# A change to a kernel

A Trainium2 kernel in raw Bass. Each change is traced through the code before it is run; then its result is given, and at the end why.

## The inputs

The reference program's inputs, by name, type and shape:

~~~text
x: float32 [8, 512, 32, 32]
L0_conv_in_w: float32 [512, 512]
L0_conv_in_b: float32 [512]
L0_conv_c1_w: float32 [256, 256]
L0_conv_c1_b: float32 [256]
L0_conv_c2_w: float32 [256, 256, 2, 2]
L0_conv_c2_b: float32 [256]
L0_conv_c3_w: float32 [256, 256, 2, 2]
L0_conv_c3_b: float32 [256]
L0_conv_out_w: float32 [512, 256]
L0_conv_out_b: float32 [512]
L0_conv_xw1: float32 [40, 256]
L0_conv_dtw1: float32 [256, 8]
L0_conv_dtb1: float32 [256]
L0_conv_Al1: float32 [256, 16]
L0_conv_Dv1: float32 [256]
L0_conv_g1: float32 [256]
L0_conv_be1: float32 [256]
L0_conv_xw2: float32 [40, 256]
L0_conv_dtw2: float32 [256, 8]
L0_conv_dtb2: float32 [256]
L0_conv_Al2: float32 [256, 16]
L0_conv_Dv2: float32 [256]
L0_conv_g2: float32 [256]
L0_conv_be2: float32 [256]
L0_conv_xw3: float32 [40, 256]
L0_conv_dtw3: float32 [256, 8]
L0_conv_dtb3: float32 [256]
L0_conv_Al3: float32 [256, 16]
L0_conv_Dv3: float32 [256]
L0_conv_g3: float32 [256]
L0_conv_be3: float32 [256]
L1_conv_qkv_w: float32 [1536, 512]
L1_conv_h_pos: float32 [32, 1, 512]
L1_conv_w_pos: float32 [1, 32, 512]
L2_conv_dw_w: float32 [512, 1, 3, 3]
L2_conv_dw_b: float32 [512]
L2_conv_ln_g: float32 [512]
L2_conv_ln_b: float32 [512]
L2_conv_off_w: float32 [512, 288]
L2_conv_off_b: float32 [288]
L2_conv_mask_w: float32 [512, 144]
L2_conv_mask_b: float32 [144]
L2_conv_in_w: float32 [512, 512]
L2_conv_in_b: float32 [512]
L2_conv_out_w: float32 [512, 512]
L2_conv_out_b: float32 [512]
~~~

## The kernel

This version passes the check below. Parts that the changes do not touch are left out, as marked.

~~~python
from contextlib import ExitStack
import numpy as np
import concourse.bass as bass
from concourse import mybir
ALU = mybir.AluOpType
ACT = mybir.ActivationFunctionType
AX = mybir.AxisListType
F32 = mybir.dt.float32
BF16 = mybir.dt.bfloat16
I32 = mybir.dt.int32
U32 = mybir.dt.uint32
P = 128
NB, C, H, W = 8, 512, 32, 32
N = H * W
CT = C // P
NH = N // 2
PT = N // P
EPS_GN, EPS_LN = 1e-5, 1e-5
DI, DT = 256, 2
NS, RDT = 16, 8
BC = 2 * NS
KX = BC + RDT
LEN = {1: N, 2: N // 4, 3: N // 16}
HEADS, HD = 8, C // 8
G, CG, KP = 16, C // 16, 9
TW = W + 1
PW = W + 2
NOFF, NMSK = G * KP * 2, G * KP
ITERS, EPS_T, EPS_D = 20, 1e-12, 1e-12
# ... lines 30 to 37 left out
COLS = {}
def _columns():
    at = 0
# ... lines 41 to 49 left out
class Order:
    def __init__(self, eng, sem):
        self.eng, self.sem, self.n = eng, sem, 0
# ... lines 53 to 56 left out
    def wait(self, n=None):
        self.eng.wait_ge(self.sem, self.n if n is None else n)
    def step(self, ins):
        self.mark(ins)
        self.wait()
# ... lines 62 to 133 left out
class Spread:
    def __init__(self, bd, dve, steps):
        self.bg, self.dve, self.steps, self.at = bd.bg, dve, steps, 0
        self.first = self.bg.begun if self.bg else 0
    def __call__(self):
        if self.bg:
            self.at += 1
            goal = self.first + (self.bg.target - self.first) * self.at // self.steps
            while self.bg.begun < goal:
                self.bg.weigh(self.dve)
    def end(self):
        if self.bg:
            self.bg.rest(self.dve)
# ... lines 147 to 153 left out
        self.chunks = NS // self.nn
# ... lines 155 to 167 left out
class Builder:
# ... lines 169 to 177 left out
    def sem(self, name):
        s = self.held.enter_context(self.nc.semaphore(f"{name}_{self.stage}"))
        self.sems.append(s)
        return s
# ... lines 182 to 200 left out
    def sb(self, ctx, name, shape, dt=F32):
        return ctx.enter_context(self.nc.sbuf_tensor(f"{name}_{self.stage}", shape, dt))
    def background(self, block, units, first=None, then=None):
# ... lines 204 to 225 left out
    def col(self, name, i=0, n=1):
        at = COLS[name][0]
        return self.cols[:, at + i:at + i + n]
    def constants(self, ctx):
        nc, io = self.nc, self.io
        self.PS = ctx.enter_context(nc.psum_tensor("PS", [P, 8, 512], F32))
        self.cols = self.sb(ctx, "cols", [P, NCOL])
        self.ident = self.sb(ctx, "ident", [P, P])
# ... lines 234 to 250 left out
        self.X = self.sb(ctx, "X", [P, CT, N])
        loaded, made = self.sem("const_loaded"), self.sem("const_made")
        vorder, a_made, a_signed = self.sem("const_order"), self.sem("A_made"), self.sem("A_signed")
        X, cols = self.X, self.cols
# ... lines 255 to 289 left out
    def group_norm(self, ctx, tag, XN, sync=None, first=None):
        nc, X, PS = self.nc, self.X, self.PS
# ... lines 292 to 297 left out
        var_ready, sd_ready, order_s = self.sem(f"gn_var{tag}"), self.sem(f"gn_sd{tag}"), self.sem(f"gn_order{tag}")
        with nc.Block() as block:
            self.background(block, SHARE["norm" + tag], first=sync)
            @block.vector
            def _(dve):
                o = Order(dve, order_s)
                spread = Spread(self, dve, 2)
# ... lines 305 to 340 left out
    def layer0(self, b, first=False):
        nc, PS, X = self.nc, self.PS, self.X
        with ExitStack() as ctx:
# ... lines 344 to 371 left out
            gated, proj, added = self.sem("gated"), self.sem("l0_proj"), self.sem("l0_added")
            with nc.Block() as block:
                self.background(block, SHARE["out"])
                @block.vector
                def _(dve):
# ... lines 377 to 379 left out
                    spread = Spread(self, dve, 2 * CT)
                    for g in range(2 * CT):
                        dve.wait_ge(proj, g + 1)
                        x = X[:, g // 2, (g % 2) * NH:(g % 2 + 1) * NH]
                        nc.vector.scalar_tensor_tensor(out=x, in0=PS[:, g, :], scalar=self.col("out_b", g // 2),
                                                       in1=x, op0=ALU.add, op1=ALU.add).then_inc(added, 1)
# ... lines 386 to 397 left out
    def l0_convs(self, ctx, b, gate, f, w_out, xw, dtw, first):
        nc, io, PS, X = self.nc, self.io, self.PS, self.X
# ... lines 400 to 404 left out
        XN = self.sb(ctx, "XN0", [P, CT, N])
        x_loaded, win_loaded, w_loaded = self.sem("x_loaded"), self.sem("win_loaded"), self.sem("l0_w_loaded")
        conv_done, conv_out = self.sem("conv_done"), self.sem("conv_out")
# ... lines 408 to 413 left out
        def first_loads(sp):
            for t in range(CT):
                sp.dma_start(X[:, t, :], src[:, t, :]).then_inc(x_loaded, 16)
# ... lines 417 to 419 left out
        self.group_norm(ctx, "0", XN, sync=first_loads, first=lambda dve: dve.wait_ge(x_loaded, 16 * CT))
# ... lines 421 to 424 left out
        with nc.Block() as block:
# ... lines 426 to 430 left out
            def _(pe):
                pe.wait_ge(win_loaded, 16)
                for n, (kind, co, h) in enumerate(groups):
# ... lines 434 to 437 left out
                    half = slice(h * NH, (h + 1) * NH)
# ... lines 439 to 456 left out
            def _(act):
                for n, (kind, co, h) in enumerate(groups):
                    act.wait_ge(conv_done, n + 1)
                    half = slice(h * NH, (h + 1) * NH)
                    if kind == "in" and co < DT:
                        dst, fn, bias = xin[:, co, half], ACT.Identity, self.col("in_b", co)
                    elif kind == "in":
                        dst, fn, bias = gate[:, co - DT, half], ACT.Silu, self.col("in_b", co)
                    elif kind == "c1":
                        dst, fn, bias = f[1][:, co, half], ACT.Identity, self.col("c1_b", co)
                    else:
                        i = 2 if kind == "c2" else 3
                        dst, fn, bias = f[i][:, co, :], ACT.Identity, self.col(f"{kind}_b", co)
                    nc.scalar.activation(dst, PS[:, n % 8, 0:dst.shape[-1]], fn, bias=bias).then_inc(conv_out, 1)
                act.wait_ge(conv_out, len(groups))
    def l0_steps(self, passes, xw, dtw, ebufs, rbufs, qb):
        nc, PS = self.nc, self.PS
        names = "xd_done xd_out lead_out left_out mid_out dt_done sp_in sp_out steps_order"
        xd_done, xd_out, lead_out, left_out, mid_out, dt_done, sp_in, sp_out, order_s = [self.sem(n) for n in names.split()]
        before = [sum(p.halves for p in passes[:i]) for i in range(len(passes) + 1)]
        with nc.Block() as block:
            self.background(block, SHARE["steps"])
            @block.tensor
            def _(pe):
                def rows(i):
# ... lines 482 to 504 left out
            def _(act):
# ... lines 506 to 515 left out
                for i, p in enumerate(passes):
                    if i + 1 < len(passes):
                        copy(i + 1)
                    for t in range(DT):
# ... lines 520 to 525 left out
                        bias = self.col(f"dtb{p.wi}", t)
                        nc.scalar.activation(p.banked(e), u, ACT.Abs, bias=bias).then_inc(sp_in, 1)
                        nc.scalar.activation(p.banked(r), u, ACT.Relu, bias=bias).then_inc(sp_in, 1)
                        act.wait_ge(sp_in, 3 * j + 1)
                        nc.scalar.activation(e[:, 0:p.L], e[:, 0:p.L], ACT.Exp, scale=-1.0).then_inc(sp_in, 1)
                    act.wait_ge(left_out, before[i + 1])
                    nc.scalar.activation(p.bc[BC:2 * BC, :], p.xd[BC:2 * BC, :], ACT.Copy).then_inc(mid_out, 1)
            @block.vector
            def _(dve):
                o = Order(dve, order_s)
                spread = Spread(self, dve, len(passes))
                for i, p in enumerate(passes):
# ... lines 538 to 550 left out
                    for c in LOG1P[-2::-1]:
                        first = o.n - DT
                        for t in range(DT):
                            o.wait(first + t + 1)
                            o.mark(nc.vector.scalar_tensor_tensor(out=q[t], in0=q[t], scalar=c, in1=e[t],
                                                                  op0=ALU.add, op1=ALU.mult))
                    first = o.n - DT
                    for t in range(DT):
                        o.wait(first + t + 1)
                        o.mark(nc.vector.tensor_tensor(p.delta[:, t, :], q[t], r[t], ALU.add))
                    first = o.n - DT
                    for t in range(DT):
                        o.wait(first + t + 1)
# ... lines 564 to 572 left out
    def l0_recurrence(self, passes, dA, dB, hs, hc, Bs, Cs):
        nc, PS = self.nc, self.PS
        names = "bc_done bc_out da_ready scanned hc_ready y_done y_kept gaps_zero weighed rec_order"
        bc_done, bc_out, da_ready, scanned, hc_ready, y_done, y_kept, gaps_zero, weighed, order_s = [self.sem(n) for n in names.split()]
        chunks = [(p, c) for p in passes for c in range(p.chunks)]
        tiles = [(ci, p, c, t) for ci, (p, c) in enumerate(chunks) for t in range(DT)]
# ... lines 579 to 586 left out
        with nc.Block() as block:
# ... lines 588 to 622 left out
            def _(act):
                def copies(ci):
                    for which, dst in ((0, Bs), (1, Cs)):
# ... lines 626 to 630 left out
                        nc.scalar.activation(dst[ci % 2][:].rearrange("p (i f) -> p i f", i=2),
                                             PS[:, 2 * which:2 * which + 2, :], ACT.Copy).then_inc(bc_out, 1)
                copies(0)
                for k, (ci, p, c, t) in enumerate(tiles):
# ... lines 635 to 638 left out
                    for j in range(p.nn):
                        n = c * p.nn + j
                        ins = nc.scalar.activation(p.body(dA[k % 3])[:, j, :], p.delta[:, t, :], ACT.Exp,
                                                   scale=self.A[:, p.w, t * NS + n:t * NS + n + 1])
# ... lines 643 to 646 left out
            def _(dve):
                o = Order(dve, order_s)
                spread = Spread(self, dve, len(runs))
# ... lines 650 to 677 left out
                for u, (k, ci, p, c, t, d) in enumerate(runs):
# ... lines 679 to 694 left out
                    nc.vector.tensor_tensor_scan(h_, a_, b_, 0.0, ALU.mult, ALU.add).then_inc(scanned, 1)
                    if u:
                        multiply(u - 1)
                    if c == 0 and t == 1 and d == 0 and p is not passes[0]:
                        keep(passes[passes.index(p) - 1])
                    spread()
# ... lines 701 to 703 left out
                spread.end()
    def l0_norms(self, ctx, passes, acc):
        nc, PS = self.nc, self.PS
        sqs = [[self.sb(ctx, f"lsq{i}{t}", [P, N]) for t in range(DT)] for i in range(2)]
        rsb = [self.sb(ctx, f"lrs{i}", [P, N]) for i in range(2)]
        names = "y_mean y_cent y_sq y_var y_ln rs_ready y_fin norms_order"
        mean_done, cent, sq_ready, var_done, ln_ready, rs_ready, fin, order_s = [self.sem(n) for n in names.split()]
        items = [(p, d) for p in passes for d in range(len(p.dirs))]
        count = len(items)
        with nc.Block() as block:
# ... lines 714 to 740 left out
            def _(act):
# ... lines 742 to 750 left out
                for n, (p, d) in enumerate(items):
# ... lines 752 to 756 left out
                    nc.scalar.activation(p.banked(rsb[n % 2]),
                                         PS[:, 4 * (n % 2) + 2:4 * (n % 2) + 2 + p.halves, 0:p.hl], ACT.Ln,
                                         bias=self.eps[:, 0:1]).then_inc(ln_ready, 1)
                    act.wait_ge(ln_ready, n + 1)
                    nc.scalar.activation(rsb[n % 2][:, 0:p.L], rsb[n % 2][:, 0:p.L], ACT.Exp, scale=-0.5)\
                        .then_inc(rs_ready, 1)
            @block.vector
            def _(dve):
                o = Order(dve, order_s)
                spread = Spread(self, dve, count)
# ... lines 767 to 771 left out
                        nc.vector.tensor_tensor(yt, yt, PS[:, 4 * (n % 2):4 * (n % 2) + p.halves, 0:p.hl],
                                                ALU.subtract).then_inc(cent, 1)
                centre(0)
                for n, (p, d) in enumerate(items):
                    if n + 1 < count:
                        centre(n + 1)
                    dve.wait_ge(rs_ready, n + 1)
                    a = acc[p.fi]
                    fresh = p.tag != "1b" and d == 0
                    for t in range(DT):
                        yt = p.y[d][:, t, :]
                        nc.vector.tensor_tensor(yt, yt, rsb[n % 2][:, 0:p.L], ALU.mult).then_inc(fin, 1)
                    for t in range(DT):
                        yt = p.y[d][:, t, :]
                        dve.wait_ge(fin, DT * n + t + 1)
                        o.mark(nc.vector.tensor_scalar(a[:, t, :] if fresh else yt, yt, self.col(f"g{p.wi}", t),
                                                       self.col(f"be{p.wi}", t), ALU.mult, ALU.add))
                    if not fresh:
                        first = o.n - DT
                        for t in range(DT):
                            o.wait(first + t + 1)
                            o.mark(nc.vector.tensor_tensor(a[:, t, :], a[:, t, :], p.y[d][:, t, :], ALU.add))
                    if p.tag in ("2", "1b") and d == len(p.dirs) - 1:
                        o.wait()
                        side = {1: W, 2: W // 2}[p.fi]
                        for t in range(DT):
                            for r in range(2):
                                fine = a[:, t, :].rearrange("p (h a w c) -> p h a w c", a=2, c=2,
                                                            w=side // 2)[:, :, r]
                                low = acc[p.fi + 1][:, t, :].rearrange("p (h w c) -> p h w c", w=side // 2, c=1)\
                                    .to_broadcast([P, side // 2, side // 2, 2])
                                o.mark(nc.vector.tensor_tensor(fine, fine, low, ALU.add))
                    spread()
                o.wait()
                spread.end()
    def layer1(self):
        nc, io, PS, X = self.nc, self.io, self.PS, self.X
        with ExitStack() as ctx:
            XN = self.sb(ctx, "XN1", [P, CT, N])
            wq = self.sb(ctx, "wqkv", [P, CT, 3 * C])
# ... lines 812 to 842 stand in the diff
                def _(pe):
                    def quarter(hp, r):
                        if r == 0 and hp:
                            pe.wait_ge(k_out, 2 * hp)
                        elif r in (1, 2):
                            pe.wait_ge(q_out, 2 * hp + r)
                        elif r == 3:
                            pe.wait_ge(k_out, 2 * hp + 1)
                        at = (r // 2) * C + hp * P
                        for k in range(CT):
                            mm = nc.tensor.matmul(PS[:, 7, :], wq[:, k, at:at + P],
# ... lines 854 to 892 stand in the diff
                            mm = nc.tensor.matmul(PS[:, m, :], XN[:, k, m * P:(m + 1) * P], wq[:, k, 2 * C:3 * C],
                                                  start=(k == 0), stop=(k == CT - 1))
                        mm.then_inc(v_done, 1)
# ... lines 896 to 964 stand in the diff
                        k3 = kk[hp % 2][:, half * NH:(half + 1) * NH].rearrange("p (h w) -> p h w", w=W)
                        hpos = self.col("h_pos", hp * H + half * rows, rows).rearrange("p (h a) -> p h a", a=1)\
                            .to_broadcast([P, rows, W])
                        wpos = self.col("w_pos", hp * W, W).rearrange("p (a w) -> p a w", a=1)\
                            .to_broadcast([P, rows, W])
# ... lines 970 to 1010 stand in the diff
    def l2_prepare_in(self, ctx, b, finish):
        nc, io, PS, X = self.nc, self.io, self.PS, self.X
        idx, wts = self.idx, self.wts
        w_loaded, x_kept = self.sem("l2_w_loaded"), self.sem("x_kept")
        w_in = self.sb(ctx, "w_in2", [P, CT, C])
        w_om = self.sb(ctx, "w_om", [P, CT, NOFF + NMSK])
        xp = [self.sb(ctx, f"xp{i}", [P, C]) for i in range(4)]
        x1 = self.sb(ctx, "x1", [P, CT, N])
        sqs = self.sb(ctx, "sq", [P, 2, N])
        sq = [sqs[:, i, :] for i in range(2)]
        sd = self.sb(ctx, "sd", [P, N])
        rs = self.sb(ctx, "rs", [P, N])
        XN = self.sb(ctx, "XN2", [P, CT, N])
        def load(sp):
            for dst, src in ((w_in[:], io["in_w2"]), (w_om[:, :, 0:NOFF], io["off_w"]),
                             (w_om[:, :, NOFF:], io["mask_w"])):
                sp.dma_start(dst, src[:]).then_inc(w_loaded, 16)
            sp.dma_start(io["keep"][bass.ds(b, 1)].rearrange("a p t f -> p (a t) f"), X[:]).then_inc(x_kept, 16)
        self.group_norm(ctx, "2", XN, sync=load)
        names = ("xp_done xp_ready dw_ready mean2_done cent2 sq2_ready var2_done sd2_ready norm2 gelu_out "
                 "om_done om_ready e2_in e2_out l2_order").split()
        (xp_done, xp_ready, dw_ready, mean_done, cent, sq_ready, var_done, sd_ready, normed, gelu_out,
         om_done, om_ready, e_in, e_out, order_s) = [self.sem(n) for n in names]
        stored = [self.sem(f"table_stored{i}") for i in range(4)]
        om = self.sb(ctx, "om", [P, PT, NOFF + NMSK])
        pos = self.sb(ctx, "pos", [P, PT * NOFF])
        flo = self.sb(ctx, "flo", [P, PT * NOFF])
        tmp = self.sb(ctx, "tmp", [P, PT * NOFF])
        ints = self.sb(ctx, "ints", [P, PT * NOFF], I32)
        mx = self.sb(ctx, "mx", [P, PT * G])
        if finish:
            dc = XN[:].rearrange("p t f -> p (t f)").rearrange("p (m c) -> p m c", m=PT)
            dcnT = x1
            w_out = sqs[:].rearrange("p i f -> p (i f)").rearrange("p (k c) -> p k c", k=CT)
            names = "dcn_loaded l2_wo_loaded x_back dcn_turned dcn_out l2_proj l2_added"
            d_loaded, wo_loaded, x_back, d_turned, d_out, p_done, p_added = [self.sem(n) for n in names.split()]
        table = io["tables"][bass.ds(b % SLOTS, 1)].rearrange("s (y x g) (k c) -> (s y) x g k c", y=TW, x=TW, k=4)
        low = om[:].rearrange("p m f -> p (m f)")[:, PT * NMSK:2 * PT * NMSK]
        rowf = om[:].rearrange("p m f -> p (m f)")[:, 0:PT * NMSK]
        with nc.Block() as block:
            def store(sp):
# ... lines 1052 to 1063 left out
                if finish:
                    sp.dma_start(X[:], io["keep"][bass.ds(b - 1, 1)].rearrange("a p t f -> p (a t) f"))\
# ... lines 1066 to 1073 left out
            self.background(block, SHARE["prepare"], first=store)
            @block.tensor
            def _(pe):
                pe.wait_ge(w_loaded, 16 * 3)
                for m in range(PT):
# ... lines 1079 to 1081 left out
                    for k in range(CT):
                        mm = nc.tensor.matmul(PS[:, m % 4, :], XN[:, k, m * P:(m + 1) * P],
# ... lines 1084 to 1086 left out
                for h in range(2):
                    for t in range(CT):
                        mm = nc.tensor.matmul(PS[:, 4 + h, :], self.mean512[:], x1[:, t, h * NH:(h + 1) * NH],
                                              start=(t == 0), stop=(t == CT - 1))
                mm.then_inc(mean_done, 1)
                for t in range(CT):
                    pe.wait_ge(sq_ready, t + 1)
                    for h in range(2):
                        mm = nc.tensor.matmul(PS[:, 6 + h, :], self.mean512[:], sq[t % 2][:, h * NH:(h + 1) * NH],
# ... lines 1096 to 1107 left out
            def _(act):
                for m in range(PT):
# ... lines 1110 to 1112 left out
                    nc.scalar.activation(xp[m % 4][:], PS[:, m % 4, :], ACT.Copy).then_inc(xp_ready, 1)
# ... lines 1114 to 1119 left out
                nc.scalar.activation(sd[:].rearrange("p (h f) -> p h f", h=2), PS[:, 6:8, :], ACT.Ln,
                                     bias=self.eps[:, 0:1]).then_inc(sd_ready, 1)
                act.wait_ge(sd_ready, 1)
                nc.scalar.activation(rs[:], sd[:], ACT.Exp, scale=-0.5).then_inc(sd_ready, 1)
                for t in range(CT):
                    act.wait_ge(normed, t + 1)
                    nc.scalar.activation(x1[:, t, :], x1[:, t, :], ACT.Gelu, scale=self.col("ln_g", t),
                                         bias=self.col("ln_b", t)).then_inc(gelu_out, 1)
                act.wait_ge(e_in, 1)
                e = tmp[:, 0:PT * NMSK]
                nc.scalar.activation(e, e, ACT.Exp).then_inc(e_out, 1)
            @block.vector
            def _(dve):
                o = Order(dve, order_s)
                spread = Spread(self, dve, 26)
                taps = [(0, 0)] + [(dy, dx) for dy in (-1, 0, 1) for dx in (-1, 0, 1) if (dy, dx) != (0, 0)]
                before = o.n
                for n, (dy, dx) in enumerate(taps):
                    for t in range(CT):
# ... lines 1139 to 1148 left out
                        ins = nc.vector.scalar_tensor_tensor(out=out, in0=win, scalar=wk, in1=out,
# ... lines 1150 to 1163 left out
                for t in range(CT):
                    nc.vector.tensor_tensor(x1[:, t, :], x1[:, t, :], rs[:], ALU.mult).then_inc(normed, 1)
# ... lines 1166 to 1215 left out
        idx_ready, wts_order = self.sem("idx_ready"), self.sem("wts_order")
        wx = pos[:].rearrange("p (n d) -> p n d", d=2)[:, :, 0]
        e = tmp[:, 0:PT * NMSK]
        with nc.Block() as block:
# ... lines 1220 to 1225 left out
            def _(dve):
# ... lines 1227 to 1232 left out
                if finish:
                    dve.wait_ge(x_back, 16)
                    for n in range(2 * CT):
                        dve.wait_ge(p_done, n + 1)
                        x = X[:, n // 2, (n % 2) * NH:(n % 2 + 1) * NH]
                        nc.vector.scalar_tensor_tensor(out=x, in0=PS[:, n, :], scalar=self.col("out_b2", n // 2),
                                                       in1=x, op0=ALU.add, op1=ALU.add).then_inc(p_added, 1)
# ... lines 1240 to 1242 left out
            if finish:
# ... lines 1244 to 1247 left out
                def _(pe):
# ... lines 1249 to 1258 left out
                    for n in range(2 * CT):
# ... lines 1260 to 1263 left out
                        mm.then_inc(p_done, 1)
# ... lines 1265 to 1271 left out
    def l2_output(self, b):
        nc, io, PS, X = self.nc, self.io, self.PS, self.X
        with ExitStack() as ctx:
# ... lines 1275 to 1277 left out
            w_loaded, d_loaded, x_back = self.sem("l2_wo_loaded"), self.sem("dcn_loaded"), self.sem("x_back")
            d_turned, d_out, p_done, p_added = [self.sem(n) for n in ("dcn_turned", "dcn_out", "l2_proj", "l2_added")]
            with nc.Block() as block:
# ... lines 1281 to 1287 left out
                def _(dve):
                    dve.wait_ge(x_back, 16)
                    for n in range(2 * CT):
                        dve.wait_ge(p_done, n + 1)
                        x = X[:, n // 2, (n % 2) * NH:(n % 2 + 1) * NH]
                        nc.vector.scalar_tensor_tensor(out=x, in0=PS[:, n, :], scalar=self.col("out_b2", n // 2),
                                                       in1=x, op0=ALU.add, op1=ALU.add).then_inc(p_added, 1)
                @block.tensor
                def _(pe):
# ... lines 1297 to 1304 left out
                    for n in range(2 * CT):
# ... lines 1306 to 1309 left out
                        mm.then_inc(p_done, 1)
# ... lines 1311 to 1317 left out
    def layer3(self, b):
        nc, io, PS, X = self.nc, self.io, self.PS, self.X
        with ExitStack() as ctx:
# ... lines 1321 to 1335 left out
            d_loaded = self.sem("d_loaded")
# ... lines 1337 to 1339 left out
            (usq_ready, sqb_done, sqb_out, sqc_done, sqc_out, gram_done, gram_out, fd_ready, fd_root, m_ready,
             w_ready, mv_done, row0_out, row1_out, col_done, raw_ready, tot_done, last_done, prop_ready,
             out_ready, order_s, init) = [self.sem(n) for n in names]
            stored = self.sem("out_stored")
            def load(sp):
                sp.dma_start(D[:], io["dist"][:]).then_inc(d_loaded, 16)
            def fill(dve):
                nc.vector.memset(wp[:], 0.0).then_inc(init, 1)
                dve.wait_ge(init, 1)
            self.group_norm(ctx, "3", U, sync=load, first=fill)
            with nc.Block() as block:
# ... lines 1351 to 1387 left out
                def _(dve):
                    o = Order(dve, order_s)
                    spread = Spread(self, dve, PT)
# ... lines 1391 to 1394 left out
                    def weigh(i):
                        dve.wait_ge(fd_root, i + 1)
                        nc.vector.tensor_tensor_reduce(M[:, i, :], fd[i % 2][:], D[:, i, :], 1.0, 0.0, ALU.mult,
                                                       ALU.add, cs[:, i:i + 1]).then_inc(m_ready, 1)
                    for i in range(PT):
# ... lines 1400 to 1403 left out
                        nc.vector.scalar_tensor_tensor(out=f2, in0=PS[:, 4 + 2 * (i % 2):6 + 2 * (i % 2), :],
                                                       scalar=-2.0,
                                                       in1=sqb[:].rearrange("p (h f) -> p h f", h=2),
                                                       op0=ALU.mult, op1=ALU.add).then_inc(gram_out, 1)
# ... lines 1408 to 1419 left out
            with nc.Block() as block:
# ... lines 1421 to 1453 left out
                def _(act):
                    for k in range(ITERS):
# ... lines 1456 to 1458 left out
                        nc.scalar.activation(row[:, 0:NH], PS[:, 0, :], ACT.Copy).then_inc(row0_out, 1)
                @block.vector
                def _(dve):
                    o = Order(dve, order_s)
                    o.n = 4
                    spread = Spread(self, dve, ITERS)
# ... lines 1465 to 1469 left out
                    for k in range(ITERS):
                        dve.wait_ge(mv_done, k + 1)
                        nc.vector.tensor_copy(row[:, NH:N], PS[:, 1, :]).then_inc(row1_out, 1)
# ... lines 1473 to 1485 left out
                        else:
                            nc.vector.tensor_tensor(wp[:, :, 0], mw[:], rinv[:], ALU.mult).then_inc(w_ready, 1)
# ... lines 1488 to 1498 left out
                    for t in range(CT):
                        o.wait(o.n - CT + 1 + t if t == 0 else o.n)
                        nc.vector.tensor_tensor(X[:, t, :], X[:, t, :], U[:, t, :], ALU.add).then_inc(out_ready, 1)
# ... lines 1502 to 1514 left out
        bd.layer0(b, first=not tail)
# ... lines 1516 to 1531 left out
def program(nc, io):
    ctx = ExitStack()
    rows = TW * TW * G
    io = dict(io, tables=nc.dram_tensor("corner_tables", (SLOTS, rows, 4 * CG), F32, kind="Internal").ap())
    with ctx:
        bd = Builder(nc, io)
        bd.rows = io["tables"].rearrange("s r f -> (s r) f")
# ... lines 1539 to 1548 left out
def _layout(i):
# ... lines 1550 to 1557 left out
    rows = np.r_[RDT:KX, 0:RDT]
# ... lines 1559 to 1584 left out
    out = {"ident": np.eye(P, dtype=f), "sel": np.tile(np.eye(BC, dtype=f), (3, 1))}
# ... lines 1586 to 1597 left out
def kernel(**inputs):
# ... lines 1599 to 1603 left out
    for name, a in {**_layout(inputs), **_shape_constants()}.items():
        a = np.ascontiguousarray(a)
        arrays[f"in_{name}_dram"] = a
        io[name] = nc.dram_tensor(f"in_{name}_dram", a.shape, _mybir.dt.from_np(a.dtype), kind="ExternalInput").ap()
    io["table"] = nc.dram_tensor("corner_table", (TW * TW * G, 4 * CG), _mybir.dt.float32, kind="Internal").ap()
    for name, shape in (("keep", (NB, P, CT, N)), ("dcn", (N, C))):
        io[name] = nc.dram_tensor(f"{name}_scratch", shape, _mybir.dt.float32, kind="Internal").ap()
    io["out"] = nc.dram_tensor("out_0_dram", (NB, C, N), _mybir.dt.float32, kind="ExternalOutput").ap()
# ... lines 1612 to 1614 left out
~~~

## The check

Each version is built for the chip and then run in the instruction-level simulator with its race detector on. The run must end, and the outputs must be finite and agree with the reference within bounds. A version can fail by a data race, a semaphore race, a deadlock, NaN or inf, wrong values, a read of memory that it has not written, or a refusal by the build. The simulator fills memory that was never written with NaN and refuses most reads of bytes that still belong to an earlier tile.

## Change 1, to the kernel above

~~~diff
--- before.py
+++ after.py
@@ -812,31 +812,30 @@
             vT = self.sb(ctx, "vT", [P, PT, C])
             q = [self.sb(ctx, f"q{i}", [P, N]) for i in range(2)]
             kk = [self.sb(ctx, f"kk{i}", [P, N]) for i in range(2)]
-            vo = [self.sb(ctx, f"vo{i}", [P, PT, P]) for i in range(2)]
-            ET = [self.sb(ctx, f"ET{i}", [P, PT, NH]) for i in range(2)]
-            E = [self.sb(ctx, f"E{i}", [P, N]) for i in range(3)]
+            ET = [[self.sb(ctx, f"ET{i}{r}", [P, PT, 2 * P]) for r in range(2)] for i in range(2)]
+            E = [self.sb(ctx, f"E{i}", [P, N]) for i in range(4)]
             nmax = self.sb(ctx, "nmax", [P, HEADS * PT])
-            rden = self.sb(ctx, "rden", [HD, NH])
-            ov = self.sb(ctx, "ov", [P, NH])
+            den = self.sb(ctx, "den", [P, HEADS * PT])
+            rden = self.sb(ctx, "rden", [P, HEADS * PT])
+            rrow = self.sb(ctx, "rrow", [P, 2 * P])
+            ov = self.sb(ctx, "ov", [P, 2 * P])
             w_loaded = self.sem("qkv_w_loaded")
-            names = ("v_done v_out p_done q_out k_out s_done max_ready e_ready t_done t_out0 t_out1 o_done den_log "
-                     "den_ready o_out vo_ready l1_order").split()
-            (v_done, v_out, p_done, q_out, k_out, s_done, max_ready, e_ready, t_done, t_out0, t_out1, o_done, den_log,
-             den_ready, o_out, vo_ready, order_s) = [self.sem(n) for n in names]
+            names = ("v_done v_out p_done q_out k_out s_done0 s_done1 max_ready e_ready t_done t_out0 t_out1 o_done0 "
+                     "o_done1 rden_ready r_done r_out o_out l1_order").split()
+            (v_done, v_out, p_done, q_out, k_out, s_done0, s_done1, max_ready, e_ready, t_done, t_out0, t_out1, o_done0,
+             o_done1, rden_ready, r_done, r_out, o_out, order_s) = [self.sem(n) for n in names]
+            s_done, o_done = (s_done0, s_done1), (o_done0, o_done1)
             def load(sp):
                 sp.dma_start(wq[:], io["qkv_w"][:]).then_inc(w_loaded, 16)
-            def fill(dve):
-                for i in range(2):
-                    nc.vector.memset(vo[i][:, :, HD:], 1.0).then_inc(order_s, 1)
-                dve.wait_ge(order_s, 2)
-            self.group_norm(ctx, "1", XN, sync=load, first=fill)
-            tiles, pair = HEADS * PT, 2 * PT
-            def quarter_at(i):
-                if i % 4 == 1 and i // pair + 1 < HEADS // 2 and i < tiles:
-                    return i // pair + 1, (i % pair) // 4
-            def output_at(i):
-                if i % 4 == 2 and i >= 6:
-                    return (i - 6) // 4
+            self.group_norm(ctx, "1", XN, sync=load)
+            pairs, steps = HEADS // 2, HEADS // 2 * PT
+            chunks = steps // 2
+            def quarter_at(j):
+                if j % 2 == 0 and j // PT + 1 < pairs:
+                    return j // PT + 1, (j % PT) // 2
+            def chunk_at(j):
+                if j % 2 == 1 and j >= 3:
+                    return (j - 3) // 2
             with nc.Block() as block:
                 self.background(block, SHARE["attention"])
                 @block.tensor
@@ -854,39 +853,55 @@
                                                   XN[:, k, (r % 2) * NH:(r % 2 + 1) * NH],
                                                   start=(k == 0), stop=(k == CT - 1))
                         mm.then_inc(p_done, 1)
-                    def scores(i):
-                        h, nt = i // PT, i % PT
-                        hp, r = h // 2, h % 2
-                        if i % pair == 0:
+                    def scores(j):
+                        hp, nt = j // PT, j % PT
+                        if nt == 0:
                             pe.wait_ge(q_out, 2 * hp + 2)
                             pe.wait_ge(k_out, 2 * hp + 2)
-                        if i >= 2:
-                            pe.wait_ge(e_ready, i - 1)
-                        rows = slice(HD * r, HD * (r + 1))
+                        if j:
+                            pe.wait_ge(e_ready, 2 * j)
                         for m in range(2):
-                            mm = nc.tensor.matmul(PS[:, 2 * (i % 2) + m, :], q[hp % 2][rows, nt * P:(nt + 1) * P],
-                                                  kk[hp % 2][rows, m * NH:(m + 1) * NH], start=True, stop=True)
-                        mm.then_inc(s_done, 1)
+                            for r in range(2):
+                                rows = slice(HD * r, HD * (r + 1))
+                                mm = nc.tensor.matmul(PS[:, 2 * r + m, :], q[hp % 2][rows, nt * P:(nt + 1) * P],
+                                                      kk[hp % 2][rows, m * NH:(m + 1) * NH], start=True, stop=True)
+                                if m == 1:
+                                    mm.then_inc(s_done[r], 1)
                     def turn(i):
                         pe.wait_ge(e_ready, i + 1)
-                        if i >= 1:
+                        if i:
                             pe.wait_ge(t_out0, i)
                             pe.wait_ge(t_out1, i)
                         for m in range(PT):
                             mm = nc.tensor.transpose(PS[:, 4 + m // 4, (m % 4) * P:(m % 4 + 1) * P],
-                                                     E[i % 3][:, m * P:(m + 1) * P], self.ident[:])
+                                                     E[i % 4][:, m * P:(m + 1) * P], self.ident[:])
                         mm.then_inc(t_done, 1)
-                    def values(j):
-                        h = j // 2
-                        pe.wait_ge(vo_ready, h + 1)
-                        pe.wait_ge(t_out0, 4 * (j + 1))
-                        pe.wait_ge(t_out1, 4 * (j + 1))
-                        if j:
-                            pe.wait_ge(o_out, j)
+                    def values(c):
+                        hp = c // (PT // 2)
+                        pe.wait_ge(t_out0, 4 * (c + 1))
+                        pe.wait_ge(t_out1, 4 * (c + 1))
+                        if c:
+                            pe.wait_ge(o_out, c)
                         for m in range(PT):
-                            mm = nc.tensor.matmul(PS[:, 6, :], vo[h % 2][:, m, :], ET[j % 2][:, m, :],
-                                                  start=(m == 0), stop=(m == PT - 1))
-                        mm.then_inc(o_done, 1)
+                            for r in range(2):
+                                h = 2 * hp + r
+                                mm = nc.tensor.matmul(PS[HD * r:HD * (r + 1), 6, 0:2 * P],
+                                                      vT[:, m, h * HD:(h + 1) * HD], ET[c % 2][r][:, m, :],
+                                                      start=(m == 0), stop=(m == PT - 1), skip_group_check=True)
+                                if m == PT - 1:
+                                    mm.then_inc(o_done[r], 1)
+                    def inverses(c):
+                        pe.wait_ge(rden_ready, c + 1)
+                        if c:
+                            pe.wait_ge(o_out, c)
+                        for a in range(2):
+                            for r in range(2):
+                                i = 4 * c + 2 * a + r
+                                mm = nc.tensor.matmul(PS[HD * r:HD * (r + 1), 6, (2 + a) * P:(3 + a) * P],
+                                                      rden[:, i:i + 1].to_broadcast([P, HD]), self.ident[:],
+                                                      start=True, stop=True, skip_group_check=True)
+                                if a == 1:
+                                    mm.then_inc(r_done, 1)
                     pe.wait_ge(w_loaded, 16)
                     for m in range(PT):
                         for k in range(CT):
@@ -896,69 +911,70 @@
                     pe.wait_ge(v_out, PT)
                     for r in range(4):
                         quarter(0, r)
-                    for i in range(tiles + 3):
-                        if i < tiles:
-                            scores(i)
-                        if 2 <= i < tiles + 2:
-                            turn(i - 2)
-                        if output_at(i) is not None:
-                            values(output_at(i))
-                        if quarter_at(i):
-                            quarter(*quarter_at(i))
+                    for j in range(steps + 2):
+                        if 1 <= j <= steps:
+                            turn(2 * j - 2)
+                        if j < steps:
+                            scores(j)
+                        if chunk_at(j) is not None:
+                            inverses(chunk_at(j))
+                            values(chunk_at(j))
+                        if 1 <= j <= steps:
+                            turn(2 * j - 1)
+                        if quarter_at(j):
+                            quarter(*quarter_at(j))
                 @block.scalar
                 def _(act):
                     def q_copy(hp, r):
                         act.wait_ge(p_done, 4 * hp + r + 1)
                         nc.scalar.activation(q[hp % 2][:, r * NH:(r + 1) * NH], PS[:, 7, :], ACT.Copy)\
                             .then_inc(q_out, 1)
-                    def v_copy(h):
-                        if h >= 2:
-                            act.wait_ge(o_done, 2 * (h - 1))
-                        nc.scalar.activation(vo[h % 2][:, :, 0:HD], vT[:, :, h * HD:(h + 1) * HD], ACT.Copy)\
-                            .then_inc(vo_ready, 1)
                     def turn_copy(i):
-                        j = i // 4
+                        c, r = i // 4, i % 2
                         act.wait_ge(t_done, i + 1)
-                        if i % 4 == 0 and j >= 2:
-                            act.wait_ge(o_done, j - 1)
-                        nc.scalar.activation(ET[j % 2][:, PT // 2:, (i % 4) * P:(i % 4 + 1) * P],
+                        if c >= 2:
+                            act.wait_ge(o_done[r], c - 1)
+                        nc.scalar.activation(ET[c % 2][r][:, PT // 2:, (i % 4 // 2) * P:(i % 4 // 2 + 1) * P],
                                              PS[:, 5, :].rearrange("p (m f) -> p m f", f=P), ACT.Copy)\
                             .then_inc(t_out1, 1)
-                    def invert(j):
-                        act.wait_ge(o_done, j + 1)
-                        if j:
-                            act.wait_ge(o_out, j)
-                        nc.scalar.activation(rden[:], PS[HD:P, 6, :], ACT.Ln).then_inc(den_log, 1)
-                        act.wait_ge(den_log, j + 1)
-                        nc.scalar.activation(rden[:], rden[:], ACT.Exp, scale=-1.0).then_inc(den_ready, 1)
+                    def exponential(i):
+                        act.wait_ge(max_ready, i + 1)
+                        if i >= 4:
+                            act.wait_ge(t_done, i - 3)
+                        r = i % 2
+                        nc.scalar.activation(E[i % 4][:].rearrange("p (h f) -> p h f", h=2),
+                                             PS[:, 2 * r:2 * r + 2, :], ACT.Exp, bias=nmax[:, i:i + 1],
+                                             accum_out=den[:, i:i + 1]).then_inc(e_ready, 1)
+                    def inverse_copy(c):
+                        act.wait_ge(r_done, 2 * (c + 1))
+                        for r in range(2):
+                            act.wait_ge(o_done[r], c + 1)
+                        if c:
+                            act.wait_ge(o_out, c)
+                        nc.scalar.activation(rrow[:], PS[:, 6, 2 * P:4 * P], ACT.Copy).then_inc(r_out, 1)
                     for m in range(PT):
                         act.wait_ge(v_done, m + 1)
                         nc.scalar.activation(vT[:, m, :], PS[:, m, :], ACT.Copy).then_inc(v_out, 1)
                     for r in range(2):
                         q_copy(0, r)
                     act.wait_ge(v_out, PT)
-                    for i in range(tiles + 4):
-                        if i and quarter_at(i - 1) and quarter_at(i - 1)[1] < 2:
-                            q_copy(*quarter_at(i - 1))
-                        if i and output_at(i - 1) is not None:
-                            invert(output_at(i - 1))
-                        if i % PT == 1 and i < tiles:
-                            v_copy(i // PT)
-                        if i < tiles:
-                            act.wait_ge(max_ready, i + 1)
-                            if i >= 3:
-                                act.wait_ge(t_done, i - 2)
-                            nc.scalar.activation(E[i % 3][:].rearrange("p (h f) -> p h f", h=2),
-                                                 PS[:, 2 * (i % 2):2 * (i % 2) + 2, :], ACT.Exp,
-                                                 bias=nmax[:, i:i + 1]).then_inc(e_ready, 1)
-                        if 2 <= i < tiles + 2:
-                            turn_copy(i - 2)
+                    for j in range(steps + 2):
+                        if 1 <= j <= steps:
+                            turn_copy(2 * j - 2)
+                        if j < steps:
+                            exponential(2 * j)
+                            exponential(2 * j + 1)
+                        if chunk_at(j) is not None:
+                            inverse_copy(chunk_at(j))
+                        if 1 <= j <= steps:
+                            turn_copy(2 * j - 1)
+                        if quarter_at(j) and quarter_at(j)[1] < 2:
+                            q_copy(*quarter_at(j))
                 @block.vector
                 def _(dve):
                     o = Order(dve, order_s)
-                    o.n = 2
                     early = 6
-                    spread = Spread(self, dve, tiles + early)
+                    spread = Spread(self, dve, steps + early)
                     def k_copy(hp, r):
                         dve.wait_ge(p_done, 4 * hp + r + 1)
                         half, rows = r - 2, H // 2
@@ -970,41 +986,51 @@
                         o.step(nc.vector.tensor_tensor(k3, PS[:, 7, :].rearrange("p (h w) -> p h w", w=W),
                                                        hpos, ALU.add))
                         nc.vector.tensor_tensor(k3, k3, wpos, ALU.add).then_inc(k_out, 1)
+                    def maximum(i):
+                        r = i % 2
+                        dve.wait_ge(s_done[r], i // 2 + 1)
+                        nc.vector.tensor_reduce(nmax[:, i:i + 1], PS[:, 2 * r:2 * r + 2, :], AX.XY, ALU.max,
+                                                negate=True).then_inc(max_ready, 1)
                     def turn_copy(i):
-                        j = i // 4
+                        c, r = i // 4, i % 2
                         dve.wait_ge(t_done, i + 1)
-                        if i % 4 == 0 and j >= 2:
-                            dve.wait_ge(o_done, j - 1)
-                        nc.vector.tensor_copy(ET[j % 2][:, 0:PT // 2, (i % 4) * P:(i % 4 + 1) * P],
+                        if c >= 2:
+                            dve.wait_ge(o_done[r], c - 1)
+                        nc.vector.tensor_copy(ET[c % 2][r][:, 0:PT // 2, (i % 4 // 2) * P:(i % 4 // 2 + 1) * P],
                                               PS[:, 4, :].rearrange("p (m f) -> p m f", f=P)).then_inc(t_out0, 1)
-                    def output(j):
-                        h, half = j // 2, j % 2
-                        hp, r = h // 2, h % 2
-                        rows = slice(HD * r, HD * (r + 1))
-                        dve.wait_ge(o_done, j + 1)
-                        dve.wait_ge(den_ready, j + 1)
-                        o.step(nc.vector.tensor_tensor(ov[rows, :], PS[0:HD, 6, :], rden[:], ALU.mult))
-                        x = X[rows, hp, half * NH:(half + 1) * NH]
-                        nc.vector.tensor_tensor(x, x, ov[rows, :], ALU.add).then_inc(o_out, 1)
+                    def invert(c):
+                        dve.wait_ge(e_ready, 4 * (c + 1))
+                        nc.vector.reciprocal(rden[:, 4 * c:4 * c + 4], den[:, 4 * c:4 * c + 4]).then_inc(rden_ready, 1)
+                    def output(c):
+                        hp, at = c // (PT // 2), c % (PT // 2) * 2 * P
+                        for r in range(2):
+                            dve.wait_ge(o_done[r], c + 1)
+                        dve.wait_ge(r_out, c + 1)
+                        o.step(nc.vector.tensor_tensor(ov[:], PS[:, 6, 0:2 * P], rrow[:], ALU.mult))
+                        x = X[:, hp, at:at + 2 * P]
+                        nc.vector.tensor_tensor(x, x, ov[:], ALU.add).then_inc(o_out, 1)
                     for _ in range(early):
                         spread()
                     for r in (2, 3):
                         k_copy(0, r)
-                    for i in range(tiles + 4):
-                        if i and quarter_at(i - 1) and quarter_at(i - 1)[1] >= 2:
-                            k_copy(*quarter_at(i - 1))
-                        if i < tiles:
-                            dve.wait_ge(s_done, i + 1)
-                            nc.vector.tensor_reduce(nmax[:, i:i + 1], PS[:, 2 * (i % 2):2 * (i % 2) + 2, :], AX.XY,
-                                                    ALU.max, negate=True).then_inc(max_ready, 1)
-                        if 2 <= i < tiles + 2:
-                            turn_copy(i - 2)
-                        if i and output_at(i - 1) is not None:
-                            output(output_at(i - 1))
-                        if i < tiles:
+                    for j in range(steps + 3):
+                        if 1 <= j <= steps:
+                            turn_copy(2 * j - 2)
+                        if j < steps:
+                            maximum(2 * j)
+                            maximum(2 * j + 1)
+                        if j >= 2 and j % 2 == 0 and j // 2 - 1 < chunks:
+                            invert(j // 2 - 1)
+                        if 1 <= j <= steps:
+                            turn_copy(2 * j - 1)
+                        if j and chunk_at(j - 1) is not None:
+                            output(chunk_at(j - 1))
+                        if quarter_at(j) and quarter_at(j)[1] >= 2:
+                            k_copy(*quarter_at(j))
+                        if j < steps:
                             spread()
                     spread.end()
-                    dve.wait_ge(o_out, 2 * HEADS)
+                    dve.wait_ge(o_out, chunks)
     def l2_prepare(self, b, finish):
         with ExitStack() as ctx:
             self.l2_prepare_in(ctx, b, finish)
~~~

### Trace

1. The diff, in order.
- Buffers: `vo` goes. `ET` becomes four [P, 8, 256] tiles, `E` goes from 3 to 4, `den` [P, 64] and `rrow` [P, 256] appear, and `rden` becomes [P, 64]. `ov` is [P, 256].
- Semaphores: `s_done` and `o_done` split in two. `rden_ready r_done r_out` replace `den_log den_ready vo_ready`.
- `fill` is removed. `quarter_at` and `chunk_at` count steps of two heads.
- PE: `scores` on banks 0-3, `turn` on 4-5, `values` on bank 6 columns 0:256, new `inverses` on bank 6 columns 256:512, and a new loop.
- ACT: `exponential` with `accum_out`, `inverse_copy`, and `v_copy` gone.
- DVE: `maximum`, `invert`, a full-width `output`, `o.n = 2` gone, and a new spread count.

2. Space and constants. `ET` stays at 32 KiB per partition. `E` adds 4 KiB, `vo` frees 8 KiB, and the small tiles shrink overall, so space falls. `steps` = 4 * 8 = 32, `chunks` = 16. Spread is built with 38 and called 6 + 32 = 38 times. `order_s` now starts at 0, matching an `Order` with n = 0, since the two memset increments went with `fill`. `group_norm` is called without `first` for tag "2" as well. This closes.

3. Scores. Do two row tiles share a bank? `PS[:, 2 * r + m, :]` puts r=0 in banks 0,1 and r=1 in banks 2,3, so concurrent row tiles never meet in a bank, which is what the Trainium skill's PSUM page demands. `s_done[r]` fires at m == 1 of its own row tile. `maximum(2j)` may read banks 0,1 while PE still writes bank 3, a different bank. `scores(j)` waits `e_ready >= 2 * j`: at j=1 both exponentials of step 0 are over, and each waited for its maximum. DVE on banks 2,3 beside ACT on 0,1 is also disjoint.

4. E ring. `exponential(i)` writes `E[i % 4]` and waits `t_done >= i - 3`. For i=4 that is 1, so turn(0) has read E[0]. For i=63 it is 60, so turn(59) is over, and 59 % 4 = 3 = 63 % 4. Turn(i) waits `e_ready >= i + 1` and both `t_out` at i, so banks 4 and 5 are empty. Closed.

5. ET slots. Tile i = 2j + r has c = i // 4 and column (i % 4 // 2) * 128. For i=6: c=1, r=0, column 128, step 3, nt=3. Chunk 1 covers steps 2 and 3. `values(1)` waits `t_out0, t_out1 >= 8`, so tiles 4-7 are copied. Overwrite at c=2 waits `o_done[r] >= 1`, meaning values(0) of that head has finished reading ET[0][r]. At c=15 it waits 14, values(13), same parity. Each head has its own counter, so no completion order between column tiles is assumed.

6. Bank 6 accumulation. Heads r=0 and r=1 interleave with `start=(m == 0)`. Does r=1's start destroy r=0's partial sum? The outputs cover partitions 0-63 and 64-127, and the skill's PSUM page confines the clear to the written 32-partition quadrants, so the groups are independent. The values start also clears bits over columns 256:512, where the inverses lie. The same page says only bits are cleared, not data, and nothing accumulates onto the inverses later. Simultaneous column tiles in one bank are allowed.

7. Inverses. out[m, n] = sum over k of `rden[k, i]` * ident[k, n] = rden[n, i]. The stationary is [128, 64] with free step 0, the moving is [128, 128], and partition 64 is a valid column tile. i = 4c + 2a + r gives head r and query tile a, matching the columns of ET. Partition dim 0 is still one row per step, so the broadcast is an ordinary free-dimension pattern. `r_done` gets two increments per chunk, one per column tile at a == 1, and ACT waits for 2 * (c + 1), needing both. Chunk c+1 cannot add early, because it waits `o_out >= c + 1`.

8. Collisions on bank 6. `inverse_copy(c)` waits for `r_done` and both `o_done`, so PE is finished there. `output(c)` waits `r_out >= c + 1`, so ACT has finished. PE returns only at `o_out >= c + 1`. Reuse of `rrow`: `inverse_copy(c)` waits `o_out >= c`, after DVE read it. Reuse of `ov`: values(c) waited for `o_out >= c`, and DVE waits for its `o_done`. The read of `ov` after its write is ordered by `o.step`.

9. Denominators. `accum_out=den[:, i:i + 1]` sums the fp32 exponentials along both free dims: all 1024 keys. `invert(c)` waits `e_ready >= 4 * (c + 1)`, columns 4c..4c+3 written. Could the accumulator start from unwritten bytes? The skill describes it as the engine's own sum given as an output, so `den` is a destination only. `rden` columns are written once each and read by PE after `rden_ready`. All sums are positive since the row maximum contributes 1.

10. Deadlock, first trips. Trip 0: scores(0) → maxima → exponentials, plus quarter(1,0). Trip 1: turn(0), scores(1) at e_ready 2, turn(1). Trip 2: DVE invert(0) needs e_ready 4, made by ACT in trip 1. Trip 3: PE turn(4), scores(3), inverses(0), values(0) needing t_out 4, given at the end of trip 2. ACT inverse_copy(0) follows its exponentials. DVE output(0) comes in trip 4 after turn_copy(7). PE's turn(7) needs e_ready 8, made by ACT in trip 3, and t_out 7, so no cycle.

11. Middle and last. Trip 5: inverses(1) waits `o_out >= 1`, given in trip 4. Pair change at j=8: scores needs q_out 4 and k_out 4. Quarters (1,0)..(1,3) come at j=0,2,4,6, and their copies at the end of the same trips. Writing q[0] for pair 2 begins at j=8 after scores(7) in PE order. Last: PE and ACT range(34) reach chunk_at(33) = 15, with rden_ready 16 from invert(15) at j=32. DVE range(35) reaches output(15) at j=34, and o_out ends at 16 = `chunks`. turn(63) is at j=32. All counts meet.

12. Layout of the result. `X[:, hp, at:at + 256]` with at = (c % 4) * 256 covers queries of nt = 2(c % 4) and the next. Partitions 64r + d hold head 2hp + r, as `vT[:, m, h * HD:...]` produces. `vT` was completed by `v_out` 8 before the PE loop. The final add has two SBUF inputs, both starting at partition 0.

13. Weighing. No fault was found. The riskiest access is the pair of interleaved accumulations beside the inverses in bank 6. It is closed by the output slice `PS[HD * r:HD * (r + 1), 6, ...]` on separate quadrants and by the `o_done` and `o_out` waits. What remains is the builder's acceptance of the broadcast stationary operand and the simulator's handling of the cleared bits. A pass is forecast.

Verdict before the run: it passes the check (chance of passing: 85 in 100).

### Result

The version passed the check.

## Why change 1 passed

A near version failed with a data race:

~~~text
PsumBankConflict: PSUM bank conflict (core 0): Activation READ(PS) and the earlier PE WRITE(PS) both use PSUM bank 6, partitions 0-31, and nothing orders them: the earlier instruction is PE instruction #725 and engine Activation is only synchronized with PE instructions through #710.
Prior Instruction I-3125 :  PE Matmult out=[dt.float32@PS_set+3072:[[4096, 64], [1, 256]]] in=[dt.float32@ET00_2_set+1792:[[2048, 128], [1, 256]], dt.float32@vT_2_set+3584:[[4096, 128], [1, 64]]] start_tensor_calc=False stop_tensor_calc=True tile_size=(128, 64) tile_position=(0, 0)  update:S[o_done0_2]++1
[cut]
~~~

From that version to this one:

~~~diff
--- before.py
+++ after.py
@@ -894,5 +894,5 @@
                         pe.wait_ge(rden_ready, c + 1)
                         if c:
-                            pe.wait_ge(r_out, c)
+                            pe.wait_ge(o_out, c)
                         for a in range(2):
                             for r in range(2):
@@ -948,4 +948,6 @@
                     def inverse_copy(c):
                         act.wait_ge(r_done, 2 * (c + 1))
+                        for r in range(2):
+                            act.wait_ge(o_done[r], c + 1)
                         if c:
                             act.wait_ge(o_out, c)
~~~

Bank 6 is where it could most easily have broken, because three engines use it: PE writes sums into `PS[HD * r:HD * (r + 1), 6, 0:2 * P]` and inverses into the upper columns, ACT copies out `PS[:, 6, 2 * P:4 * P]`, and DVE reads `PS[:, 6, 0:2 * P]`. PE issues `inverses` first and `values` right after. A wait on `r_done` alone therefore lets ACT read while the value matmuls still write the bank. The columns are disjoint, but the rule on the skill's PSUM page, which the message also applies, goes by bank and quadrant.

The near version lacked `act.wait_ge(o_done[r], c + 1)`. Its message names an ACT read against the PE write that updates `o_done0_2`, with ACT synchronized only through #710. The operands (`ET00`, `vT` at 3584) fit m = 7, r = 0. If #710 is the last inverse matmul, which is likely, #725 is the fifteenth of the sixteen value matmuls.

The other hunk replaces `pe.wait_ge(r_out, c)` with `pe.wait_ge(o_out, c)`. It keeps the next `inverses` off bank 6 while DVE's `output` still reads it. That conflict alone was not run.

The trace in hindsight. Step 8 decided it: it found both `o_done` waits before ACT's read, `r_out` before DVE's, and `o_out` before PE's return. Step 7 adds the `o_out` wait that stops `inverses` of the next chunk. The recount agrees: 38 spread calls, 16 chunks, `invert(15)` at j=32, `output(15)` at j=34. The pass settles step 13's doubt about the builder accepting the broadcast stationary operand. It also shows that the simulator accepts the interleaved starts in bank 6. For the chip, those starts rest on the skill page's per-quadrant clear, cited in step 6. One point rested on left-out lines: step 8's ordering of `ov` by `o.step` goes through `mark`, whose body is not printed.

To carry over. When a change places a second PE result in a bank that another engine drains, check that the reader waits for every PE write issued to that bank in the quadrants it reads, not only for the columns it reads. Check also that PE's next write there waits for the bank's last reader.
